# A change to a kernel

A Trainium2 kernel in raw Bass. Each change is traced through the code before it is run; then its result is given, and at the end why.

## The inputs

From the reference program:

~~~python
kernel_name = 'mk_gnn_preln_d2_gnn_r64_0c8cec'
~~~

The reference program's inputs, by name, type and shape:

~~~text
x: float32 [100000, 128]
src: int32 [25000]
dst: int32 [25000]
edge_type_8: int32 [25000]
L0_gnn_W: float32 [128, 128]
L0_gnn_att_src: float32 [4, 32]
L0_gnn_att_dst: float32 [4, 32]
L0_gnn_bias: float32 [128]
L1_gnn_message_W: float32 [8, 128, 128]
L1_gnn_message_b: float32 [8, 128]
L1_gnn_gru_w_ih: float32 [384, 128]
L1_gnn_gru_w_hh: float32 [384, 128]
L1_gnn_gru_b_ih: float32 [384]
L1_gnn_gru_b_hh: float32 [384]
~~~

## The kernel

This version passes the check below. Parts that the changes do not touch are left out, as marked.

~~~python
from contextlib import ExitStack
import concourse.bass as bass
from concourse import mybir
ALU = mybir.AluOpType
ACT = mybir.ActivationFunctionType
F32 = mybir.dt.float32
BF16 = mybir.dt.bfloat16
I32 = mybir.dt.int32
U32 = mybir.dt.uint32
F = 128
ROWS = 125
TILES = 4
# ... lines 13 to 36 left out
def skewed(eng, chunks, unroll, stages):
    stages = [(st[0], st[1], st[2] if len(st) > 2 else 0) for st in stages]
    last_lag = max(lag + more for lag, _, more in stages)
    first = -(-(last_lag + unroll) // unroll)
    last = chunks // unroll
    def step(turn, lane, known):
        for lag, body, more in stages:
            if known and not 0 <= turn * unroll + lane - lag < chunks + more:
                continue
            body(Step(unroll, turn + (lane - lag) // unroll, (lane - lag) % unroll))
    for s in range(first * unroll):
        step(s // unroll, s % unroll, True)
    with eng.Fori(first, last) as turn:
        for lane in range(unroll):
            step(turn, lane, False)
    for s in range(last * unroll, chunks + last_lag):
        step(s // unroll, s % unroll, True)
# ... lines 54 to 59 left out
def build(nc, x, src, dst, etype, W, att_src, att_dst, bias, msg_W, msg_b, w_ih, w_hh, b_ih, b_hh, out):
    N, E = x.shape[0], src.shape[0]
    NODE_CHUNKS, EDGE_CHUNKS, EDGE_TILES = N // CHUNK, E // CHUNK, E // ROWS
    HALF = EDGE_TILES // 2
    assert N % (4 * CHUNK) == 0 and E % (2 * CHUNK) == 0 and HALF <= 128 and W.shape[0] == F
    x1_table = nc.dram_tensor("x1_table", (N, F), F32).ap()
    x1_edges = nc.dram_tensor("x1_edges", (E, F), F32).ap()
    with ExitStack() as ctx:
# ... lines 68 to 82 left out
        def tile_rows(a, shift=0):
            return a[shift:shift + E].rearrange("(h t p) -> t h p", h=2, p=ROWS)
# ... lines 85 to 401 left out
        with ExitStack() as dctx:
# ... lines 403 to 406 left out
            U = 8
# ... lines 408 to 444 left out
            with nc.Block() as block:
                @block.sync
                def _(sp):
# ... lines 448 to 453 left out
                    def store_x1(c):
                        sp.wait_ge(x1, c.n + 1)
                        pass_on(sp, sp_passed)
                        sp.dma_start(rows_of(x1_table, c), X1[c.slot(8)][:, :, :]).then_inc(x1_stored[c.slot(8)], 16)
# ... lines 458 to 461 left out
                    skewed(sp, NODE_CHUNKS, U, [(0, load), (6, store_x1), (14, store_out)])
                    for i, s in enumerate(x1_stored):
                        sp.wait_ge(s, 16 * fills(NODE_CHUNKS, 8, i))
                    for i, s in enumerate(out_stored):
                        sp.wait_ge(s, 16 * fills(NODE_CHUNKS, 4, i))
                @block.gpsimd
                def _(pool):
# ... lines 469 to 487 left out
                    skewed(pool, NODE_CHUNKS, U, [(8, h_minus_n), (0, rstds, 3)])
                @block.vector
                def _(dve):
                    for b in range(4):
                        dve.memset(ST[b][:, :, :, :], 1.0).then_inc(filled, 1)
                    dve.wait_ge(filled, 4)
                    def stats_0(c):
                        dve.wait_ge(x_landed[c.slot(8)], 16 * c.uses(8))
                        if c.has_before(4):
                            dve.wait_ge(sums, c.n - 3)
                        for j in range(TILES):
                            i = dve.bn_stats(ST[c.slot(4)][:, 0, j, :], X[c.slot(8)][:, j, :])
                        i.then_inc(bn0, 1)
                    def stats_1(c):
                        dve.wait_ge(x1, c.n + 1)
                        if c.has_before(1):
                            dve.wait_ge(sums, c.n)
                        for j in range(TILES):
                            i = dve.bn_stats(ST[c.before(-3).slot(4)][:, 1, j, :], X1[c.slot(8)][:, j, :])
                        i.then_inc(bn1, 1)
                    def sum_halves(c):
                        b = c.slot(4)
                        if not c.known() or c.n < NODE_CHUNKS:
                            dve.wait_ge(bn0, c.n + 1)
                        if c.has_before(3):
                            dve.wait_ge(bn1, c.n - 2)
                        if c.has_before(4):
                            dve.wait_ge(nb, c.n - 3)
                            dve.wait_ge(ve, c.n - 3)
                        moments(dve, ST[b], SS[b][:, :, :], MM[b][:, :, :], DD[b][:, :, :], sums)
                    def square(c):
                        b = c.slot(4)
                        dve.wait_ge(sums, c.n + 1)
                        dve.scalar_tensor_tensor(QQ[b][:, :, :], DD[b][:, :, :], 0.25, DD[b][:, :, :], ALU.mult, ALU.mult).then_inc(squared, 1)
                    def variance(c):
                        b = c.slot(4)
                        dve.wait_ge(squared, c.n + 1)
                        if c.has_before(4):
                            dve.wait_ge(rstd, c.n - 3)
                        dve.scalar_tensor_tensor(VE[b][:, :, :], SS[b][:, :, :], 1.0 / F, QQ[b][:, :, :], ALU.mult, ALU.add).then_inc(ve, 1)
                    def shift(c):
                        b = c.slot(4)
                        dve.wait_ge(rstd, c.n + 1)
                        if c.has_before(4):
                            dve.wait_ge(norm0, c.n - 3)
                        if c.has_before(7):
                            dve.wait_ge(norm1, c.n - 6)
                            dve.wait_ge(norm1a, c.n - 6)
                        dve.scalar_tensor_tensor(NB[b][:, :, :], MM[b][:, :, :], -0.5, RS[b][:, :, :], ALU.mult, ALU.mult).then_inc(nb, 1)
                    def add_x1(c):
                        dve.wait_ge(wmm, c.n + 1)
                        if c.has_before(8):
                            dve.wait_ge(x1_stored[c.slot(8)], 16 * (c.uses(8) - 1))
                            dve.wait_ge(outsum, c.n - 7)
                        dve.tensor_tensor(X1[c.slot(8)][:, :, :], P_W[0:ROWS, :].rearrange("p (j f) -> p j f", j=TILES),
                                          X[c.slot(8)][:, :, :], ALU.add).then_inc(x1, 1)
                    def norm_1(c):
                        b = c.before(-3).slot(4)
                        dve.wait_ge(nb, c.n + 4)
                        if c.has_before(2):
                            dve.wait_ge(tr1, c.n - 1)
                        for j in range(NORM_ACT, TILES):
                            i = dve.tensor_scalar(H1N[c.slot(2)][:, j, :], X1[c.slot(8)][:, j, :], RS[b][:, 1, j:j + 1], NB[b][:, 1, j:j + 1],
                                                  ALU.mult, ALU.add)
                        i.then_inc(norm1, 1)
                    def reset_gate(c):
                        dve.wait_ge(gates, c.n + 1)
                        dve.wait_ge(r_ready, c.n + 1)
                        if c.has_before(2):
                            dve.wait_ge(nn, c.n - 1)
                        dve.scalar_tensor_tensor(NT[c.slot(2)][:, :], P_N[c.slot(2)][:, 0:CHUNK], bhh[:, 2:3], R[c.slot(2)][:, :],
                                                 ALU.add, ALU.mult).then_inc(nt, 1)
                    def mix(c):
                        b = c.slot(2)
                        dve.wait_ge(zdiff, c.n + 1)
                        if c.has_before(2):
                            dve.wait_ge(trd, c.n - 1)
                        dve.tensor_tensor(D3[b][:, :], D2[b][:, :], NN[b][:, :], ALU.add).then_inc(summed, 1)
                    def add_out(c):
                        b = c.slot(4)
                        dve.wait_ge(trd, c.n + 1)
                        if c.has_before(4):
# ... lines 570 to 577 stand in the diff
                    def norm_0(c):
                        b = c.slot(4)
                        act.wait_ge(nb, c.n + 1)
                        if c.has_before(2):
                            act.wait_ge(tr0, c.n - 1)
                        for j in range(TILES):
                            i = act.activation(HN[c.slot(2)][:, j, :], X[c.slot(8)][:, j, :], ACT.Identity, bias=NB[b][:, 0, j:j + 1],
                                               scale=RS[b][:, 0, j:j + 1])
                        i.then_inc(norm0, 1)
                    def norm_1(c):
                        b = c.before(-3).slot(4)
                        act.wait_ge(nb, c.n + 4)
                        if c.has_before(2):
                            act.wait_ge(tr1, c.n - 1)
                        for j in range(NORM_ACT):
                            i = act.activation(H1N[c.slot(2)][:, j, :], X1[c.slot(8)][:, j, :], ACT.Identity, bias=NB[b][:, 1, j:j + 1],
                                               scale=RS[b][:, 1, j:j + 1])
                        i.then_inc(norm1a, 1)
                    def relu_0(c):
                        act.wait_ge(tr0, c.n + 1)
                        if c.has_before(2):
                            act.wait_ge(wmm, c.n - 1)
                        act.activation(HT[c.slot(2)][:, :], P_T0[:, 0:CHUNK], ACT.Relu).then_inc(relu0, 1)
                    def relu_1(c):
                        act.wait_ge(tr1, c.n + 1)
                        if c.has_before(4):
                            act.wait_ge(gates, c.n - 3)
                            act.wait_ge(diff, c.n - 3)
                        act.activation(H1T[c.slot(4)][:, :], P_T1[:, 0:CHUNK], ACT.Relu).then_inc(relu1, 1)
                    def sigmoids(c):
                        b = c.slot(2)
                        act.wait_ge(gates, c.n + 1)
                        if c.has_before(2):
                            act.wait_ge(nt, c.n - 1)
                            act.wait_ge(zdiff, c.n - 1)
                        act.activation(R[b][:, :], P_R[:, 0:CHUNK], ACT.Sigmoid, bias=bsum[:, 0:1]).then_inc(r_ready, 1)
                        act.activation(Z[b][:, :], P_Z[:, 0:CHUNK], ACT.Sigmoid, bias=bsum[:, 1:2]).then_inc(z_ready, 1)
                    def tanh(c):
                        b = c.slot(2)
                        act.wait_ge(nt, c.n + 1)
                        if c.has_before(2):
# ... lines 619 to 625 stand in the diff
                        for j in range(TILES):
                            i = pe.transpose(bank_[:, j * ROWS:(j + 1) * ROWS], S[:, j, :], ident[0:ROWS, 0:ROWS])
                        i.then_inc(done, 1)
                    def tr_0(c):
                        pe.wait_ge(norm0, c.n + 1)
                        if c.has_before(1):
                            pe.wait_ge(relu0, c.n)
                        transposes(P_T0, HN[c.slot(2)], tr0)
                    def w_mm(c):
                        if c.has_before(1):
                            pe.wait_ge(x1, c.n)
                        pe.matmul(P_W[0:ROWS, :], ones_bf[:, 0:ROWS], bias_parts[:, :, :].rearrange("p j f -> p (j f)"), start=True, stop=False)
                        pe.wait_ge(relu0, c.n + 1)
                        for j in range(TILES):
                            i = pe.matmul(P_W[0:ROWS, j * F:(j + 1) * F], HT[c.slot(2)][:, j * ROWS:(j + 1) * ROWS], W_sb[:, :],
                                          start=False, stop=(j == TILES - 1))
                        i.then_inc(wmm, 1)
                    def tr_1(c):
                        pe.wait_ge(norm1, c.n + 1)
                        pe.wait_ge(norm1a, c.n + 1)
                        if c.has_before(1):
                            pe.wait_ge(relu1, c.n)
                        transposes(P_T1, H1N[c.slot(2)], tr1)
                    def gate_mm(c):
                        pe.wait_ge(relu1, c.n + 1)
                        if c.has_before(1):
                            pe.wait_ge(r_ready, c.n)
                            pe.wait_ge(z_ready, c.n)
                        if c.has_before(2):
                            pe.wait_ge(nt, c.n - 1)
                        for g, P in enumerate((P_R, P_Z, P_N[c.slot(2)])):
                            i = pe.matmul(P[:, 0:CHUNK], whh_T[:, g, :], H1T[c.slot(4)][:, :], start=True, stop=True)
                        i.then_inc(gates, 1)
                    def tr_out(c):
                        pe.wait_ge(summed, c.n + 1)
                        if c.has_before(1):
                            pe.wait_ge(outsum, c.n)
                        for j in range(TILES):
                            i = pe.transpose(P_O[0:ROWS, j * F:(j + 1) * F], D3[c.slot(2)][:, j * ROWS:(j + 1) * ROWS], ident[:, :])
                        i.then_inc(trd, 1)
                    skewed(pe, NODE_CHUNKS, U, [(7, gate_mm), (3, w_mm), (5, tr_1), (10, tr_out), (2, tr_0)])
        end_phase()
        U = 8
        class EdgeFront:
            def __init__(self, memory, pre):
                def ring(name, depth, shape, dt=F32):
                    return [memory.enter_context(nc.sbuf_tensor(f"{pre}{name}{i}", shape, dt)) for i in range(depth)]
                def sem(name):
                    return new_sem((f"{pre}_{name}"))
                self.ring, self.sem = ring, sem
                self.XG = ring("XG", 8 if pre == "g" else 4, [ROWS, 2 * TILES, F])
                self.HN = ring("HN", 2, [ROWS, 2 * TILES, F])
                self.H = ring("H", 4 if pre == "g" else 8, [F, 2, CHUNK])
                self.ST = ring("ST", 2, [ROWS, 2 * TILES, 6])
                self.SS = ring("SS", 2, [ROWS, 2 * TILES])
                self.MM = ring("MM", 4, [ROWS, 2 * TILES])
                self.DD = ring("DD", 2, [ROWS, 2 * TILES])
                self.QQ = ring("QQ", 2, [ROWS, 2 * TILES])
                self.VE = ring("VE", 2, [ROWS, 2, 2 * TILES])
                self.RS = ring("RS", 2, [ROWS, 2, 2 * TILES])
                self.NB = ring("NB", 2, [ROWS, 2 * TILES])
                self.IX = ring("IX", 4, [ROWS, 2 * TILES], U32)
                self.IE = ring("IE", 4, [ROWS, TILES], U32)
                self.KC = ring("KC", 4, [F, 2, CHUNK])
                self.OUT = ring("OUT", 4, [ROWS, TILES, F])
                self.gathered = [sem(f"gathered{i}") for i in range(4)]
                self.own_landed = [sem(f"own_landed{i}") for i in range(4)]
                self.kc_landed = [sem(f"kc_landed{i}") for i in range(4)]
                self.scattered = [sem(f"scattered{i}") for i in range(4)]
                self.sp_passed, self.pool_passed = sem("sp_passed"), sem("pool_passed")
                self.idx, self.ends = sem("idx"), sem("ends")
                self.bn, self.sums, self.squared = sem("bn"), sem("sums"), sem("squared")
                self.ve, self.rstd, self.nb = sem("ve"), sem("rstd"), sem("nb")
                self.norm, self.tr, self.relu = sem("norm"), sem("tr"), sem("relu")
                self.x_out = sem("x_out")
        def load_keep_cut(sp, s, c, used):
            b = c.slot(4)
            if c.has_before(4):
                for u in used:
                    sp.wait_ge(u, c.n - 3)
                pass_on(sp, s.sp_passed)
            sp.dma_start(s.KC[b][:, :, :], e_keep_cut[:, bass.ds(c.n * CHUNK, CHUNK)].partition_broadcast(128)).then_inc(s.kc_landed[b], 16)
        def gather(pool, s, c, table, tiles, freed):
            b = c.slot(4)
            depth = len(s.XG)
            pool.wait_ge(s.idx, c.n + 1)
            if c.has_before(depth):
                pool.wait_ge(freed, c.n + 1 - depth)
            pass_on(pool, s.pool_passed)
            for j in range(tiles):
                pool.indirect_dma_start(out=s.XG[c.slot(depth)][:, j, :], out_offset=None, in_=table,
                                        in_offset=bass.IndirectOffsetOnAxis(ap=s.IX[b][:, j:j + 1], axis=0),
                                        bounds_check=N - 1, oob_is_err=False).then_inc(s.gathered[b], 16)
        def edge_rstd(pool, s, c):
            if c.slot(2) == 0:
                return
            p = c.slot(4) // 2
            pool.wait_ge(s.ve, c.n + 1)
            if c.has_before(4):
                pool.wait_ge(s.norm, c.n - 3)
                pool.wait_ge(s.nb, c.n - 3)
            pool.tensor_tensor(s.RS[p][:, :, :], s.VE[p][:, :, :], minus_half[0:ROWS, :].rearrange("p (k j) -> p k j", k=2),
                               ALU.pow).then_inc(s.rstd, 1)
        def scatter(pool, s, c, to):
            b = c.slot(4)
            pool.wait_ge(s.x_out, c.n + 1)
            pool.wait_ge(s.ends, c.n + 1)
            pass_on(pool, s.pool_passed)
            for j in range(TILES):
                pool.indirect_dma_start(out=to, out_offset=bass.IndirectOffsetOnAxis(ap=s.IE[b][:, j:j + 1], axis=0),
                                        in_=s.OUT[b][:, j, :], in_offset=None,
                                        bounds_check=N - 1, oob_is_err=False).then_inc(s.scattered[b], 16)
# ... lines 738 to 767 left out
            moments(dve, s.ST[b], s.SS[b][:, :], s.MM[c.slot(4)][:, :], s.DD[b][:, :], s.sums)
        def edge_square(dve, s, c):
            b = c.slot(2)
            dve.wait_ge(s.sums, c.n + 1)
            dve.scalar_tensor_tensor(s.QQ[b][:, :], s.DD[b][:, :], 0.25, s.DD[b][:, :], ALU.mult, ALU.mult).then_inc(s.squared, 1)
        def edge_variance(dve, s, c):
            b = c.slot(2)
            dve.wait_ge(s.squared, c.n + 1)
            if c.has_before(4):
                dve.wait_ge(s.rstd, c.uses(2) - 2)
            dve.scalar_tensor_tensor(s.VE[c.slot(4) // 2][:, b, :], s.SS[b][:, :], 1.0 / F, s.QQ[b][:, :], ALU.mult, ALU.add).then_inc(s.ve, 1)
        def edge_shift(dve, s, c):
            b = c.slot(2)
            dve.wait_ge(s.rstd, c.uses(2))
            if c.has_before(2):
                dve.wait_ge(s.norm, c.n - 1)
            dve.scalar_tensor_tensor(s.NB[b][:, :], s.MM[c.slot(4)][:, :], -0.5, s.RS[c.slot(4) // 2][:, b, :], ALU.mult, ALU.mult).then_inc(s.nb, 1)
        def edge_norm(act, s, c):
            b = c.slot(2)
            act.wait_ge(s.nb, c.n + 1)
            if c.has_before(2):
                act.wait_ge(s.tr, c.n - 1)
            for j in range(2 * TILES):
                i = act.activation(s.HN[b][:, j, :], s.XG[c.slot(len(s.XG))][:, j, :], ACT.Identity, bias=s.NB[b][:, j:j + 1],
                                   scale=s.RS[c.slot(4) // 2][:, b, j:j + 1])
            i.then_inc(s.norm, 1)
        def edge_transposes(pe, s, c, banks):
            b = c.slot(2)
            pe.wait_ge(s.norm, c.n + 1)
            if c.has_before(1):
                pe.wait_ge(s.relu, c.n)
            for j in range(2 * TILES):
                i = pe.transpose(banks[j // TILES][:, j % TILES * ROWS:(j % TILES + 1) * ROWS], s.HN[b][:, j, :], ident[0:ROWS, 0:ROWS])
            i.then_inc(s.tr, 1)
        def edge_relu(act, s, c, banks, used):
            act.wait_ge(s.tr, c.n + 1)
            depth = len(s.H)
            if c.has_before(depth):
                for u in used:
                    act.wait_ge(u, c.n + 1 - depth)
            for k in range(2):
                i = act.activation(s.H[c.slot(len(s.H))][:, k, :], banks[k][:, 0:CHUNK], ACT.Relu)
            i.then_inc(s.relu, 1)
        def wait_scatters(pool, s):
            for i, m in enumerate(s.scattered):
                pool.wait_ge(m, 16 * TILES * fills(EDGE_CHUNKS, 4, i))
        def chunk_rows(table, c):
            return table[bass.ds(c.n * CHUNK, CHUNK), :].rearrange("(j p) f -> p j f", p=ROWS)
        with ExitStack() as gctx:
            s = EdgeFront(gctx, "g")
            ring, sem = s.ring, s.sem
            LR = ring("LR", 2, [F, 2, CHUNK])
            L = ring("L", 1, [F, 2, CHUNK])[0]
            TOP = ring("TOP", 1, [F, CHUNK])[0]
            LIFT = ring("LIFT", 1, [F, CHUNK])[0]
            MX = ring("MX", 1, [F, CHUNK + 1])[0]
            ARG = ring("ARG", 2, [F, 3, CHUNK])
            EX = ring("EX", 2, [F, 3, CHUNK])
            PV = ring("PV", 1, [F, CHUNK])[0]
            QV = ring("QV", 1, [F, CHUNK])[0]
            UV = ring("UV", 1, [F, CHUNK])[0]
            PQ = ring("PQ", 2, [F, CHUNK])
            ACC = ring("ACC", 2, [F, CHUNK])
            DEN = ring("DEN", 2, [F, CHUNK])
            DENS = ring("DENS", 1, [ROWS, TILES * HEADS])[0]
            RD = ring("RD", 2, [ROWS, TILES * HEADS])
            SCALED = ring("SCALED", 2, [ROWS, TILES * F])
            (values, lmm, logits, leaky, top, lift, mx, arg, ex, carry, pv, uv, acc, den, dens, rd, scaled, tro, pq) = map(
                sem, "values lmm logits leaky top lift mx arg ex carry pv uv acc den dens rd scaled tro pq".split())
            own_stored = [sem(f"own_stored{i}") for i in range(4)]
            P_S, P_D, P_VS, P_VD, P_E, P_SELF, P_O, P_DEN = bank
            with nc.Block() as block:
                @block.sync
                def _(sp):
                    def store_own(c):
                        sp.wait_ge(s.x_out, c.n + 1)
                        pass_on(sp, s.sp_passed)
                        sp.dma_start(chunk_rows(x1_edges, c), s.OUT[c.slot(4)][:, :, :]).then_inc(own_stored[c.slot(4)], 16)
                    skewed(sp, EDGE_CHUNKS, U, [(2, lambda c: load_keep_cut(sp, s, c, (lmm, mx, lift))), (9, store_own)])
                    for i, m in enumerate(own_stored):
# ... lines 848 to 856 stand in the diff
                    def logit_mm(c):
                        b = c.slot(4)
                        pe.wait_ge(s.relu, c.n + 1)
                        if c.has_before(1):
                            pe.wait_ge(logits, 2 * c.n)
                        pe.matmul(P_E[:, 0:CHUNK], Wlog_src[:, :], s.H[b][:, 0, :], start=True, stop=False)
                        pe.matmul(P_E[:, 0:CHUNK], Wlog_dst[:, :], s.H[b][:, 1, :], start=False, stop=True)
                        pe.matmul(P_SELF[:, 0:CHUNK], Wlog_self[:, :], s.H[b][:, 1, :], start=True, stop=False)
                        pe.wait_ge(s.kc_landed[b], 16 * c.uses(4))
                        pe.matmul(P_SELF[:, 0:CHUNK], far_row[:, :], s.KC[b][:, 0, :], start=False, stop=True).then_inc(lmm, 1)
                    def value_mm(c):
                        b = c.slot(4)
                        if c.has_before(1):
                            pe.wait_ge(pv, 2 * c.n)
                        pe.matmul(P_VS[:, 0:CHUNK], W_sb[:, :], s.H[b][:, 0, :], start=True, stop=True)
                        pe.matmul(P_VD[:, 0:CHUNK], W_sb[:, :], s.H[b][:, 1, :], start=True, stop=True).then_inc(values, 1)
                    def tr_out(c):
                        b = c.slot(2)
                        pe.wait_ge(den, c.n + 1)
                        if c.has_before(1):
                            pe.wait_ge(scaled, c.n)
                        for j in range(TILES):
                            pe.matmul(P_DEN[0:ROWS, j * HEADS:(j + 1) * HEADS], DEN[b][:, j * ROWS:(j + 1) * ROWS], head_sel[:, :],
                                      start=True, stop=True)
                        pe.wait_ge(acc, c.n + 1)
                        for j in range(TILES):
                            i = pe.transpose(P_O[0:ROWS, j * F:(j + 1) * F], ACC[b][:, j * ROWS:(j + 1) * ROWS], ident[:, :])
                        i.then_inc(tro, 1)
                    skewed(pe, EDGE_CHUNKS, U, [(4, logit_mm), (3, lambda c: edge_transposes(pe, s, c, (P_S, P_D))), (5, value_mm),
                                                (6, tr_out)])
                @block.scalar
                def _(act):
                    def raw_logits(c):
                        b = c.slot(2)
                        act.wait_ge(lmm, c.n + 1)
                        if c.has_before(2):
                            act.wait_ge(leaky, c.n - 1)
                        act.activation(LR[b][:, 0, :], P_E[:, 0:CHUNK], ACT.Copy).then_inc(logits, 1)
                        act.activation(LR[b][:, 1, :], P_SELF[:, 0:CHUNK], ACT.Copy).then_inc(logits, 1)
                    def exps(c):
                        b = c.slot(2)
                        act.wait_ge(arg, 3 * (c.n + 1))
                        if c.has_before(2):
                            act.wait_ge(acc, c.n - 1)
                            act.wait_ge(pq, c.n - 1)
                        act.activation(EX[b][:, :, :], ARG[b][:, :, :], ACT.Exp).then_inc(ex, 1)
                    def divide(c):
                        b = c.slot(2)
                        C = F // HEADS
                        act.wait_ge(rd, c.n + 1)
                        if c.has_before(2):
                            act.wait_ge(s.x_out, c.n - 1)
                        for k in range(TILES * HEADS):
                            i = act.activation(SCALED[b][:, k * C:(k + 1) * C], P_O[0:ROWS, k * C:(k + 1) * C], ACT.Copy,
                                               scale=RD[b][:, k:k + 1])
                        i.then_inc(scaled, 1)
                    skewed(act, EDGE_CHUNKS, U, [(3, lambda c: edge_norm(act, s, c)), (7, divide), (4, raw_logits),
                                                 (3, lambda c: edge_relu(act, s, c, (P_S, P_D), (values, lmm))), (5, exps)])
                @block.vector
                def _(dve):
                    def attend(c):
                        new = not c.known() or c.n < EDGE_CHUNKS
                        old = c.has_before(1)
                        b = c.slot(2)
                        o = 1 - b
                        KC = s.KC[c.slot(4)]
                        d = c.before(1)
                        first = d.known() and d.n == 0
                        if old:
                            dve.wait_ge(ex, d.n + 1)
                            dve.tensor_tensor(PQ[o][:, :], EX[o][:, 0, :], EX[o][:, 1, :], ALU.add).then_inc(pq, 1)
                        if new:
                            dve.wait_ge(logits, 2 * (c.n + 1))
                            dve.scalar_tensor_tensor(L[:, :, :], LR[b][:, :, :], SLOPE, LR[b][:, :, :], ALU.mult, ALU.max).then_inc(leaky, 1)
                            if c.known() and c.n == 0:
                                dve.memset(MX[:, 0:1], 0.0).then_inc(carry, 1)
                            else:
                                dve.tensor_copy(MX[:, 0:1], MX[:, CHUNK:CHUNK + 1]).then_inc(carry, 1)
                        if old:
                            dve.wait_ge(values, d.n + 1)
# ... lines 937 to 985 left out
                    def add_rows(c):
# ... lines 987 to 991 left out
                        dve.tensor_tensor(s.OUT[b][:, :, :], SCALED[c.slot(2)][:, :].rearrange("p (j f) -> p j f", j=TILES),
                                          s.XG[c.slot(8)][:, TILES:2 * TILES, :],
                                          ALU.add).then_inc(s.x_out, 1)
                    skewed(dve, EDGE_CHUNKS, U, [(0, lambda c: edge_index(dve, s, c, 2 * TILES)), (3, lambda c: edge_shift(dve, s, c)),
# ... lines 996 to 1000 left out
        with ExitStack() as mctx:
# ... lines 1002 to 1021 left out
            with nc.Block() as block:
                @block.sync
                def _(sp):
# ... lines 1025 to 1037 left out
                    def load_x1(c):
                        b = c.slot(4)
                        if c.has_before(4):
                            sp.wait_ge(s.x_out, c.n - 3)
                            pass_on(sp, s.sp_passed)
                        sp.dma_start(X1[b][:, :, :], chunk_rows(x1_edges, c)).then_inc(x1_landed[b], 16)
                    skewed(sp, EDGE_CHUNKS, U, [(0, load_own), (3, load_types), (4, lambda c: load_keep_cut(sp, s, c, (msum,))), (8, load_x1)])
                @block.gpsimd
                def _(pool):
# ... lines 1047 to 1054 left out
                    skewed(pool, EDGE_CHUNKS, U, [(8, h_minus_n), (11, lambda c: scatter(pool, s, c, out)),
                                                  (0, lambda c: gather(pool, s, c, x1_table, TILES, s.norm)),
                                                  (2, lambda c: edge_rstd(pool, s, c))])
                    wait_scatters(pool, s)
                @block.tensor
                def _(pe):
# ... lines 1061 to 1084 left out
                    def tr_out(c):
                        pe.wait_ge(summed, c.n + 1)
                        if c.has_before(1):
                            pe.wait_ge(s.x_out, c.n)
# ... lines 1089 to 1091 left out
                    skewed(pe, EDGE_CHUNKS, U, [(10, tr_out), (7, gate_mm), (6, messages), (4, lambda c: edge_transposes(pe, s, c, (P_S, P_D)))])
                @block.scalar
                def _(act):
                    def sigmoids(c):
# ... lines 1096 to 1102 left out
                    def tanh(c):
# ... lines 1104 to 1109 left out
                    skewed(act, EDGE_CHUNKS, U, [(4, lambda c: edge_norm(act, s, c)), (7, sigmoids), (7, tanh),
                                                 (4, lambda c: edge_relu(act, s, c, (P_S, P_D), (diff, msg)))])
                @block.vector
                def _(dve):
# ... lines 1114 to 1146 left out
                    def mix(c):
# ... lines 1148 to 1152 left out
                    def add_rows(c):
# ... lines 1154 to 1158 left out
                        dve.tensor_tensor(s.OUT[b][:, :, :], P_O[0:ROWS, :].rearrange("p (j f) -> p j f", j=TILES),
                                          X1[b][:, :, :], ALU.add).then_inc(s.x_out, 1)
                    skewed(dve, EDGE_CHUNKS, U, [(0, lambda c: edge_index(dve, s, c, TILES)), (4, lambda c: edge_shift(dve, s, c)),
# ... lines 1162 to 1164 left out
                                                 (2, lambda c: edge_variance(dve, s, c)), (7, candidate), (9, mix), (6, total)])
# ... lines 1166 to 1182 left out
~~~

## The check

Each version is built for the chip and then run in the instruction-level simulator with its race detector on. The run must end, and the outputs must be finite and agree with the reference within bounds. A version can fail by a data race, a semaphore race, a deadlock, NaN or inf, wrong values, a read of memory that it has not written, or a refusal by the build. The simulator fills memory that was never written with NaN and refuses most reads of bytes that still belong to an earlier tile.

## Change 1, to the kernel above

~~~diff
--- before.py
+++ after.py
@@ -570,8 +570,8 @@
                             dve.wait_ge(out_stored[b], 16 * (c.uses(4) - 1))
                         dve.tensor_tensor(OUT[b][:, :, :], P_O[0:ROWS, :].rearrange("p (j f) -> p j f", j=TILES),
                                           X1[c.slot(8)][:, :, :], ALU.add).then_inc(outsum, 1)
-                    skewed(dve, NODE_CHUNKS, U, [(2, shift, 3), (0, stats_0), (5, norm_1), (11, add_out), (3, add_x1),
-                                                 (3, stats_1), (0, sum_halves, 3), (9, mix), (0, square, 3), (7, reset_gate),
+                    skewed(dve, NODE_CHUNKS, U, [(2, shift, 3), (8, reset_gate), (5, norm_1), (0, stats_0), (3, add_x1),
+                                                 (3, stats_1), (9, mix), (0, sum_halves, 3), (11, add_out), (0, square, 3),
                                                  (0, variance, 3)])
                 @block.scalar
                 def _(act):
@@ -619,7 +619,7 @@
                             act.wait_ge(summed, c.n - 1)
                             act.wait_ge(diff, c.n - 1)
                         act.activation(NN[b][:, :], NT[b][:, :], ACT.Tanh, bias=bih[:, 2:3]).then_inc(nn, 1)
-                    skewed(act, NODE_CHUNKS, U, [(3, relu_0), (8, tanh), (5, norm_1), (2, norm_0), (7, sigmoids), (5, relu_1)])
+                    skewed(act, NODE_CHUNKS, U, [(3, relu_0), (2, norm_0), (8, tanh), (5, norm_1), (7, sigmoids), (5, relu_1)])
                 @block.tensor
                 def _(pe):
                     def transposes(bank_, S, done):
@@ -848,9 +848,9 @@
                         sp.wait_ge(m, 16 * fills(EDGE_CHUNKS, 4, i))
                 @block.gpsimd
                 def _(pool):
-                    skewed(pool, EDGE_CHUNKS, U, [(8, lambda c: scatter(pool, s, c, x1_table)),
-                                                  (0, lambda c: gather(pool, s, c, x, 2 * TILES, s.x_out)),
-                                                  (1, lambda c: edge_rstd(pool, s, c))])
+                    skewed(pool, EDGE_CHUNKS, U, [(0, lambda c: gather(pool, s, c, x, 2 * TILES, s.x_out)),
+                                                  (1, lambda c: edge_rstd(pool, s, c)),
+                                                  (8, lambda c: scatter(pool, s, c, x1_table))])
                     wait_scatters(pool, s)
                 @block.tensor
                 def _(pe):
~~~

### Trace

1. The hunks.
- Hunk 1, vector queue of the node phase: the `skewed(dve, ...)` stage list is reordered. `reset_gate` goes from lag 7 to lag 8 and to second place, `stats_0` goes after `norm_1`, `mix` goes before `sum_halves`, and `add_out` (lag 11) goes from before `add_x1` (lag 3) to near the end. Semaphores: `outsum`, `x1`, `nt`, `nn`, `summed`. Buffers: the X1 ring (8), NT (2), P_N (2).
- Hunk 2, scalar queue: `norm_0` moves ahead of `tanh` and `norm_1`. Buffers: HN, NN, H1N.
- Hunk 3, pool queue of the attention phase: `gather` and `edge_rstd` now precede `scatter`. Buffers: XG (8), OUT (4). Semaphores: `x_out`, `idx`, `gathered`, `scattered`.

2. How a stage list becomes a queue. `step` runs `for lag, body, more in stages:`, and each body gets chunk `s - lag`. So in one step the instructions stand on the engine's queue in list order, and a wait holds everything after it. The Trainium skill's PSUM page says the VectorE queue is strict FIFO. A wait in an earlier stage therefore cannot be met by an increment of a later stage in the same step or beyond.

3. Hunk 1, `reset_gate` at lag 8. Question: does chunk c still get its inputs, and does anyone upstream need it sooner? It waits `gates >= c+1` (PE step c+7), `r_ready >= c+1` (scalar step c+7) and `nn >= c-1`, which is `tanh(c-2)` at scalar step c+6. Consumers: `gate_mm(c+2)` waits `nt >= c+1` at PE step c+9, `sigmoids(c+2)` waits the same at scalar step c+9, and `tanh(c)` waits `nt >= c+1` at scalar step c+8. All are at or after vector step c+8, and at that step only `shift` stands ahead of it. The visible edges leave room; NT and P_N keep their guards.

4. Hunk 1, `mix` (9) before `add_out` (11). `mix(c)` waits `trd >= c-1`, which PE gives from `tr_out(c-2)` at PE step c+8. `tr_out(c-2)` needs `outsum >= c-2`, from `add_out(c-3)` at vector step c+8. At vector step c+9 that lies behind, so this pair closes.

5. Hunk 1, `add_x1` against `add_out`. Question: X1 has 8 slots, and the wait for the previous user is
`if c.has_before(8):` ... `dve.wait_ge(outsum, c.n - 7)`.
The increment is in `add_out`: `... X1[c.slot(8)][:, :, :], ALU.add).then_inc(outsum, 1)`, once per chunk. So `add_x1(c)` needs the add_outs of chunks 0 to c-8.

At step s, `add_x1` has c = s-3 and needs `add_out(s-11)`. That body has lag 11, so `add_out(s-11)` belongs to the same step s. In the list before the change `(11, add_out)` stood directly ahead of `(3, add_x1)`; now `add_x1` is fifth and `add_out` ninth.

6. By hand.
- Step 10: `add_x1(7)`, `has_before(8)` is false, no wait on `outsum`. `add_out` has chunk -1 and is skipped.
- Step 11: `add_x1(8)`, slot 0, waits `outsum >= 1`. Its value is 0: `add_out(0)` is the first that increments it, and it comes later in step 11 on the same queue.

No printed line outside `add_out` increments `outsum`, and a wait for one finished `add_out` cannot be met before `add_out(0)` issues. The vector queue stops here. `x1_stored[0]`, waited on just before, is satisfied by `store_x1(0)` on the sync queue, so it does not alter the result.

7. Does chunk 8 exist? For this list the largest `lag + more` is 11, so `first = ceil(19/8) = 3`. The prologue covers steps 0 to 23, and a loop from turn 3 to `chunks // 8` with the epilogue starting at `last * unroll` is only consistent for 24 chunks or more. Step 11 is in the unrolled prologue, filtered only by `0 <= 8 < NODE_CHUNKS`. The wait is real.

8. Hunk 2. `norm_0(s-2)` ahead of `tanh(s-8)`: it waits `nb >= s-1`, from `shift(s-2)`, the first vector stage of step s, and `tr0 >= s-3`, from PE step s-2. The printed lines show no cycle here.

9. Hunk 3. `gather(s)` waits `x_out >= s-7`, exactly the chunk s-8 that `scatter(s-8)` also waits for, plus `idx >= s+1` from the first vector stage of that step. OUT reuse behind `add_rows` and the stage that raises `ends` lie in omitted lines, so nothing is claimed about them. XG keeps its guard. This phase comes after the node phase in any case.

10. Weighing. Hunk 2 and the printed part of hunk 3 show no fault. The vector queue's wait on its own later `add_out` holds on every schedule, from chunk 8 on; all guards remain, and the trace shows no race before it. After it PE, scalar, pool and sync starve in turn. The forecast is a deadlock at `add_x1(8)`.

Verdict before the run: it deadlocks (chance of passing: 2 in 100).

### Result

The version deadlocked.

~~~text
DeadlockException: Deadlock detected!
simulate(): machine quiescent with 14 timeline(s) still parked — deadlock:
  Core 0: DVE waits for an instruction of its own.
  The program has branches, so an instruction said to be still to come may never run.
  Core 0: DVE is stuck at I-1854 (TensorTensor, kernel.py:542): n_outsum (Sem145) is 0 and must be >= 1. DVE I-1872 (TensorTensor, kernel.py:571) would add 1, but comes 13 instructions after this wait, on the same engine; 31 more instructions would add to it.
  Core 0: PE is stuck at I-3978 (Matmult, kernel.py:664): n_outsum (Sem145) is 0 and must be >= 1. DVE I-1872 (TensorTensor, kernel.py:571) would add 1, but comes 13 instructions after I-1854, where DVE is stuck; 31 more instructions would add to it.
  Core 0: SP is stuck at I-747 (EventSemaphore, just before kernel.py:457): n_x1 (Sem131) is 8 and must be >= 9. DVE I-1854 (TensorTensor, kernel.py:542) would add 1, but DVE is stuck at it; 23 more instructions would add to it.
  Core 0: PL is stuck at I-1268 (EventSemaphore, just before kernel.py:478): n_ve 
~~~

## Trying a fix

Steps 5 and 6 found this fault. DVE's I-1854 is `add_x1(8)`, which needs `n_outsum` at 1, and I-1872 is `add_out(0)`, 13 instructions later in step 11. PE and SP wait behind it; the PL line is cut. `add_out` must again precede `add_x1`.

~~~diff
--- before.py
+++ after.py
@@ -571,6 +571,6 @@
                         dve.tensor_tensor(OUT[b][:, :, :], P_O[0:ROWS, :].rearrange("p (j f) -> p j f", j=TILES),
                                           X1[c.slot(8)][:, :, :], ALU.add).then_inc(outsum, 1)
-                    skewed(dve, NODE_CHUNKS, U, [(2, shift, 3), (8, reset_gate), (5, norm_1), (0, stats_0), (3, add_x1),
-                                                 (3, stats_1), (9, mix), (0, sum_halves, 3), (11, add_out), (0, square, 3),
+                    skewed(dve, NODE_CHUNKS, U, [(2, shift, 3), (8, reset_gate), (5, norm_1), (0, stats_0), (11, add_out), (3, add_x1),
+                                                 (3, stats_1), (9, mix), (0, sum_halves, 3), (0, square, 3),
                                                  (0, variance, 3)])
                 @block.scalar
~~~

At step s, `add_out(s-11)` now precedes `add_x1(s-3)`, whose count it supplies. It needs `tr_out(s-11)` from PE step s-1, fed by `mix(s-11)` at vector step s-2, so no printed cycle remains. All lags, guards and buffers stay. The risk lies in left-out lines: the waits of `h_minus_n` and `rstds`, and the attention stages around hunk 3, which the deadlock kept from running. That risk looks small. Chance of passing: 91 in 100.

The patched version passed the check.

The run confirms that `add_x1` needs `add_out` ahead of it in the same step; the patched version was not run on a chip. The patch cures the fault and leaves every wait in place. It gives up only the late place of `add_out`, and with it `mix` ahead of `add_out`. Hunks 2 and 3 passed together with the patched list, so no run proves either alone.

## Why change 1 failed

The deciding rule is the strict FIFO queue of VectorE, from the Trainium skill's PSUM page, applied to the printed stage list: a wait whose producer stands later on the same queue is never met. Before the change, `(11, add_out)` directly ahead of `(3, add_x1)` protected these lines, at the same lags and with the same wait. A chip would stop at the same wait; that was not run.

The trace in hindsight. The forecast of a deadlock was right. Steps 5 and 6 decided it, and they hold. The patched version keeps `(8, reset_gate)`, `(9, mix)` ahead of the sums, the scalar order and the pool order of the attention phase, so its pass bears out steps 3, 8 and 9 for the simulator, for these changes together. It does not test step 4, because there `add_out` stands ahead of `mix` again. Step 9 made no claim on OUT reuse and `ends`, which lie in left-out lines, and said so.

To carry over. When stages of a software-pipelined list are reordered on one in-order queue, check each wait whose producer is on the same queue. For the wait that guards the reuse of a ring slot, if the producer's lag exceeds the waiter's by exactly the ring depth, both share a step and the producer must stand first; if it exceeds it by more, no order within the step helps.
